# Rescheduling across the three-phase sandwich kernel: split QK weight load and interleaved V projection, retuned attention chunk placement, and a split dense matmul in the finish phase

A Trainium2 kernel in raw Bass, reviewed for correctness before it was run.

## The reference

~~~python
import numpy as np
import jax
import jax.numpy as jnp
def _softmax(x, axis=-1):
    return jax.nn.softmax(x, axis=axis)
def _gelu(x):
    return jax.nn.gelu(x, approximate=True)
def _silu(x):
    return jax.nn.silu(x)
def _sigmoid(x):
    return jax.nn.sigmoid(x)
def _layernorm(x, axis=-1, eps=1e-05):
    m = jnp.mean(x, axis=axis, keepdims=True)
    v = jnp.var(x, axis=axis, keepdims=True)
    return (x - m) / jnp.sqrt(v + eps)
def _scatter_add(tgt, idx, src, axis=0):
    return tgt.at[idx].add(src)
def _segment_sum(src, seg, n):
    return jax.ops.segment_sum(src, seg, n)
kernel_name = 'mk_sandwich_d1_jaxref_r4_9863d5'
def setup_inputs(seed: int=0):
    np.random.seed(seed)
    _w = jnp.asarray
    def _L0_attn_setup():
        import jax, jax.numpy as jnp
        import numpy as np
        HIDDEN = 1024
        N_HEADS = 32
        N_KV = 8
        HEAD_DIM = HIDDEN // N_HEADS
        Q_PER_KV = N_HEADS // N_KV
        SEQ = 512
        ROPE_BASE = 1000000.0
        POS_SCALE = 1.0
        SM_SCALE = 1.0 / HEAD_DIM
        BLOCK = 64
        LOCAL_BLOCKS = 16
        VERT_STRIDE = 8
        def _blocksparse_mask(seq_len):
            nb = seq_len // BLOCK
            qb = np.arange(nb)[:, None]
            kb = np.arange(nb)[None, :]
            bmask = (kb <= qb) & ((qb - kb < LOCAL_BLOCKS) | ((kb + 1) % VERT_STRIDE == 0))
            emask = np.kron(bmask, np.ones((BLOCK, BLOCK), dtype=bool))
            i = np.arange(seq_len)
            emask &= i[:, None] >= i[None, :]
            return jnp.asarray(emask)
        def _rope(x, cos, sin):
            x1, x2 = jnp.split(x, 2, axis=-1)
            rot = jnp.concatenate([-x2, x1], axis=-1)
            return x * cos[None, :, None, :] + rot * sin[None, :, None, :]
        key = jax.random.key(seed)
        k1, k2, k3, k4, k5 = jax.random.split(key, 5)
        qkv_out = (N_HEADS + 2 * N_KV) * HEAD_DIM
        return {'hidden_states': jax.random.normal(k1, (1, SEQ, HIDDEN), dtype=jnp.float32), 'w_qkv': jax.random.normal(k2, (qkv_out, HIDDEN), dtype=jnp.float32) * 0.02, 'b_qkv': jnp.zeros((qkv_out,), dtype=jnp.float32), 'w_dense': jax.random.normal(k3, (HIDDEN, HIDDEN), dtype=jnp.float32) * 0.02, 'b_dense': jnp.zeros((HIDDEN,), dtype=jnp.float32)}
    _L0_attn_in = _L0_attn_setup()
    def _L0_ffn_setup():
        import jax, jax.numpy as jnp
        import numpy as np
        NUM_EXPERTS = 8
        TOP_K = 2
        RANK = 16
        LORA_ALPHA = 32
        SCALING = LORA_ALPHA / RANK
        key = jax.random.key(seed)
        ks = jax.random.split(key, 6)
        B, S, D_IN, D_OUT = (4, 512, 1024, 1024)
        x = jax.random.normal(ks[0], (B, S, D_IN), dtype=jnp.float32)
        W_base = jax.random.normal(ks[1], (D_OUT, D_IN), dtype=jnp.float32) * 0.02
        b_base = jax.random.normal(ks[2], (D_OUT,), dtype=jnp.float32) * 0.02
        W_router = jax.random.normal(ks[3], (NUM_EXPERTS, D_IN), dtype=jnp.float32) * 0.02
        A = jax.random.normal(ks[4], (NUM_EXPERTS, RANK, D_IN), dtype=jnp.float32) * 0.02
        Bm = jax.random.normal(ks[5], (D_OUT, RANK), dtype=jnp.float32) * 0.02
        Bm = jnp.broadcast_to(Bm, (NUM_EXPERTS, D_OUT, RANK)) * jnp.arange(1, NUM_EXPERTS + 1, dtype=jnp.float32)[:, None, None] * 0.2
        return {'x': x, 'W_base': W_base, 'b_base': b_base, 'W_router': W_router, 'A': A, 'B': Bm}
    _L0_ffn_in = _L0_ffn_setup()
    _d = {'L0_attn_hidden_states': _L0_attn_in['hidden_states'], 'L0_attn_w_qkv': _L0_attn_in['w_qkv'], 'L0_attn_b_qkv': _L0_attn_in['b_qkv'], 'L0_attn_w_dense': _L0_attn_in['w_dense'], 'L0_attn_b_dense': _L0_attn_in['b_dense'], 'L0_ffn_W_base': _L0_ffn_in['W_base'], 'L0_ffn_b_base': _L0_ffn_in['b_base'], 'L0_ffn_W_router': _L0_ffn_in['W_router'], 'L0_ffn_A': _L0_ffn_in['A'], 'L0_ffn_B': _L0_ffn_in['B']}
    _x0 = _d['L0_attn_hidden_states']
    _d['L0_attn_hidden_states'] = jax.random.normal(jax.random.fold_in(jax.random.key(seed), 1), (2, 2048, 1024), dtype=_x0.dtype)
    del _x0
    return _d
def reference(L0_attn_hidden_states, L0_attn_w_qkv, L0_attn_b_qkv, L0_attn_w_dense, L0_attn_b_dense, L0_ffn_W_base, L0_ffn_b_base, L0_ffn_W_router, L0_ffn_A, L0_ffn_B):
    def _L0_attn_ref(hidden_states, w_qkv, b_qkv, w_dense, b_dense):
        import jax, jax.numpy as jnp
        import numpy as np
        HIDDEN = 1024
        N_HEADS = 32
        N_KV = 8
        HEAD_DIM = HIDDEN // N_HEADS
        Q_PER_KV = N_HEADS // N_KV
        SEQ = 512
        ROPE_BASE = 1000000.0
        POS_SCALE = 1.0
        SM_SCALE = 1.0 / HEAD_DIM
        BLOCK = 64
        LOCAL_BLOCKS = 16
        VERT_STRIDE = 8
        def _blocksparse_mask(seq_len):
            nb = seq_len // BLOCK
            qb = np.arange(nb)[:, None]
            kb = np.arange(nb)[None, :]
            bmask = (kb <= qb) & ((qb - kb < LOCAL_BLOCKS) | ((kb + 1) % VERT_STRIDE == 0))
            emask = np.kron(bmask, np.ones((BLOCK, BLOCK), dtype=bool))
            i = np.arange(seq_len)
            emask &= i[:, None] >= i[None, :]
            return jnp.asarray(emask)
        def _rope(x, cos, sin):
            x1, x2 = jnp.split(x, 2, axis=-1)
            rot = jnp.concatenate([-x2, x1], axis=-1)
            return x * cos[None, :, None, :] + rot * sin[None, :, None, :]
        B, S, _ = hidden_states.shape
        qkv = jnp.einsum('bsh,oh->bso', hidden_states, w_qkv) + b_qkv
        qkv = qkv.reshape(B, S, N_KV, Q_PER_KV + 2, HEAD_DIM)
        q = qkv[:, :, :, :Q_PER_KV].reshape(B, S, N_HEADS, HEAD_DIM)
        k = qkv[:, :, :, Q_PER_KV]
        v = qkv[:, :, :, Q_PER_KV + 1]
        inv_freq = 1.0 / ROPE_BASE ** (jnp.arange(0, HEAD_DIM, 2, dtype=jnp.float32) / HEAD_DIM)
        t = jnp.arange(S, dtype=jnp.float32) * POS_SCALE
        freqs = jnp.outer(t, inv_freq)
        emb = jnp.concatenate([freqs, freqs], axis=-1)
        cos, sin = (jnp.cos(emb), jnp.sin(emb))
        q = _rope(q, cos, sin)
        k = _rope(k, cos, sin)
        k = jnp.repeat(k, Q_PER_KV, axis=2)
        v = jnp.repeat(v, Q_PER_KV, axis=2)
        mask = _blocksparse_mask(S)
        scores = jnp.einsum('bqhd,bkhd->bhqk', q, k) * SM_SCALE
        scores = jnp.where(mask[None, None], scores, jnp.finfo(scores.dtype).min)
        probs = jax.nn.softmax(scores, axis=-1)
        ctx = jnp.einsum('bhqk,bkhd->bqhd', probs, v).reshape(B, S, HIDDEN)
        out = jnp.einsum('bsh,oh->bso', ctx, w_dense) + b_dense
        return out
    def _L0_ffn_ref(x, W_base, b_base, W_router, A, B):
        import jax, jax.numpy as jnp
        import numpy as np
        NUM_EXPERTS = 8
        TOP_K = 2
        RANK = 16
        LORA_ALPHA = 32
        SCALING = LORA_ALPHA / RANK
        bs, seq, d_in = x.shape
        T = bs * seq
        xf = x.reshape(T, d_in)
        base = xf @ W_base.T + b_base
        logits = xf @ W_router.T
        rw, sel = jax.lax.top_k(logits, TOP_K)
        rw = jax.nn.softmax(rw, axis=-1)
        onehot = jax.nn.one_hot(sel, NUM_EXPERTS, dtype=rw.dtype)
        w = jnp.einsum('tk,tke->te', rw, onehot)
        h = jnp.einsum('td,erd->ter', xf, A)
        lora = jnp.einsum('ter,te,eor->to', h, w, B) * SCALING
        return (base + lora).reshape(bs, seq, -1)
    x = L0_attn_hidden_states
    x = x + _layernorm(_L0_attn_ref(_layernorm(x, axis=-1), L0_attn_w_qkv, L0_attn_b_qkv, L0_attn_w_dense, L0_attn_b_dense), axis=-1)
    x = x + _layernorm(_L0_ffn_ref(_layernorm(x, axis=-1), L0_ffn_W_base, L0_ffn_b_base, L0_ffn_W_router, L0_ffn_A, L0_ffn_B), axis=-1)
    return x
_drawn_inputs = setup_inputs
def setup_inputs(seed=0):
    import zlib
    import numpy as np
    out = dict(_drawn_inputs(seed))
    spreads = {'L0_attn_b_qkv': (0.0, 0.1), 'L0_attn_b_dense': (0.0, 0.1)}
    factors = {'L0_ffn_b_base': 3.226}
    for name, (base, spread) in spreads.items():
        noise = np.random.default_rng([zlib.crc32(name.encode()), seed]).standard_normal(out[name].shape)
        drawn = base * np.exp(spread * noise) if base else spread * noise
        out[name] = jnp.asarray(drawn.astype(out[name].dtype))
    for name, factor in factors.items():
        out[name] = (out[name] * factor).astype(out[name].dtype)
    return out
~~~

## The kernel before

This version passed the check below.

Parts that the change does not touch are left out, as marked.

~~~python
from contextlib import ExitStack
import numpy as np
import concourse.bass as bass
from concourse import mybir
F32 = mybir.dt.float32
F32R = mybir.dt.float32r
BF16 = mybir.dt.bfloat16
ALU = mybir.AluOpType
ACT = mybir.ActivationFunctionType
AX = mybir.AxisListType
P = 128
BATCH, SEQ, HID = 2, 2048, 1024
HEADS, GROUPS = 32, 8
HD = HID // HEADS
QPG = HEADS // GROUPS
EXPERTS, RANK = 8, 16
ER = EXPERTS * RANK
KC = HID // P
TG = 512
NTG = BATCH * SEQ // TG
TPG = TG // P
UPB = SEQ // TG
QK_TILES = GROUPS + GROUPS * HD // P
BLOCK, LOCAL, VERT = 64, 16, 8
BPT = P // BLOCK
LT = LOCAL // BPT
EPS = 1e-5
SM_SCALE = 1.0 / HD
NEG = -1.0e30
CREDIT = 16
# ... lines 31 to 45 left out
def steps_of(unit):
# ... lines 47 to 49 left out
    for key in range(0, last + 1):
# ... lines 51 to 54 left out
        end = mid
        if first <= key + LT <= last:
            end = mid + (P if edge_is_vertical(key + LT) else BLOCK)
        if (BPT * key + 2) % VERT == 0 and has_vertical(last) and key + LT < last:
            end = TG
        if end > start:
            steps.append((key, start, mid, end))
    steps.sort(key=lambda s: (s[0] != first, s[0]))
    assert steps[0][1] == 0 and steps[0][2] == TG
    return steps
def bank_width(tile, seg):
    width = max_segments(tile)[seg][1]
    return width + BLOCK if seg == 0 and has_vertical(tile) else width
SLOTS = 6
def interleave(steps, chunks):
    LEAD, MARGIN, FIXED_STEP, FIXED_CHUNK = 0.42, 0.008, 150, 130
    places, now = [], 0
    for u in range(UPB):
        for s, (_, start, _, end) in enumerate(steps[u]):
            span = end - start + FIXED_STEP
            places += [(now + span * slot / SLOTS, u, s, slot) for slot in range(SLOTS)]
            now += span
    cost = [bank_width(u * TPG + tl, seg) + FIXED_CHUNK for u in range(UPB) for tl, _, seg in chunks[u]]
    order = [(u, c) for u in range(UPB) for c in range(len(chunks[u]))]
    slots = [[[[] for _ in range(SLOTS)] for _ in steps[u]] for u in range(UPB)]
    rows = [{} for _ in range(UPB)]
    both = [(time - now, u, s, slot, True) for time, u, s, slot in places] + [(*p, False) for p in places]
    first, spent, at = [], 0, -1
    taken = []
    for (u, c), width in zip(order, cost):
        time = (spent / sum(cost) - LEAD) * now
        spent += width
        at = next(i for i, p in enumerate(both) if i > at and p[0] >= time and i not in taken)
        _, pu, ps, slot, wrap = both[at]
        slots[pu][ps][slot].append((u + (UPB if wrap else 0), c))
        if c == len(chunks[u]) - 1:
            row = next(i for i, p in enumerate(both) if p[0] >= both[at][0] + MARGIN * now
                       and p[3] == 0 and p[2] + 1 < len(steps[p[1]]))
            taken += [row, row + 1]
            _, pu, ps, _, row_wrap = both[row]
# ... lines 95 to 108 left out
    for unit, count in reversed(turned):
        at = [i for i, e in enumerate(first) if e[0] == "chunk" and base[e[1]] + e[2] == count]
        first.insert(at[0] if at else len(first), ("row", unit, count))
    return slots, rows, first
def project(nc, x, w_qk, b_qk, w_v, b_v, rope, ident, q_hi, q_lo, k_hi, k_lo, v_out):
    with ExitStack() as ctx:
        sb = lambda name, shape, dt=F32: ctx.enter_context(nc.sbuf_tensor(name, shape, dt))
        ps = lambda name: ctx.enter_context(nc.psum_tensor(name, [P, 512], F32))
        sem = lambda name: ctx.enter_context(nc.semaphore(name))
        wqk = sb("wqk", [P, KC, QK_TILES * P])
        wv = sb("wv", [P, KC, GROUPS * HD])
        bqk = sb("bqk", [P, QK_TILES])
        bv = sb("bv", [P, GROUPS * HD])
        idn = sb("idn_p", [P, P])
        xin = sb("xin", [P, TPG, HID])
        stats = sb("stats_p", [P, TPG, 2, 6])
# ... lines 125 to 128 left out
        xn = [sb(f"xn{i}", [P, HID]) for i in range(2)]
        x_t = [sb(f"x_t{i}", [P, KC, TG]) for i in range(2)]
        cos_sin = [sb(f"cos_sin{i}", [P, 2, TG]) for i in range(2)]
        raw = [sb(f"raw{i}", [P, TG]) for i in range(2)]
        swapped = [sb(f"swapped{i}", [P, TG]) for i in range(2)]
        with_cos = [sb(f"with_cos{i}", [P, TG]) for i in range(2)]
        with_sin = [sb(f"with_sin{i}", [P, TG]) for i in range(2)]
        turned = [sb(f"turned{i}", [P, TG]) for i in range(2)]
        hi = [sb(f"hi{i}", [P, TG], F32R) for i in range(2)]
        lo = [sb(f"lo{i}", [P, TG], F32R) for i in range(2)]
        v_sb = [sb(f"v_sb{i}", [P, GROUPS * HD]) for i in range(2)]
        ps_t = [ps(f"ps_t{i}") for i in range(2)]
        ps_qk = [ps(f"ps_qk{i}") for i in range(4)]
        ps_v = [ps(f"ps_v{i}") for i in range(2)]
        passed = sem("passed_p")
        weights_in = sem("weights_in")
        consts_in = sem("consts_in")
        wv_in = sem("wv_in")
        x_in = [sem(f"x_in{t}") for t in range(TPG)]
        rope_in = [sem(f"rope_in{i}") for i in range(2)]
        stats_done = sem("stats_done")
        aggr_done = sem("aggr_done")
        eps_done = sem("eps_done")
        rstd_done = sem("rstd_done")
        xn_done = sem("xn_done")
        tr_done = sem("tr_done")
        xt_done = sem("xt_done")
        qk_done = sem("qk_done")
        raw_done = sem("raw_done")
        swap_done = sem("swap_done")
        cos_done = sem("cos_done")
        sin_done = sem("sin_done")
        turned_done = sem("turned_done")
        hi_done = sem("hi_done")
        lo_done = sem("lo_done")
        vps_done = sem("vps_done")
        v_done = sem("v_done")
        qk_stored = [sem(f"qk_stored{i}") for i in range(2)]
        v_stored = [sem(f"v_stored{i}") for i in range(2)]
        def x_tile(n, t):
            return x[bass.ds((n * TPG + t) * P, P), :]
        def table_loads(n, j):
            return (n - j) * 8 + 16
        NORM_AT = [1, 3, 5, 7]
        MOVE_AT = [2, 4, 6, 8]
        LAST = NTG - 1
        def loop_groups(eng, body):
            with eng.Fori(0, NTG // 2 - 1) as i:
                for j in range(2):
                    body(i * 2 + j, j, False)
            for j in range(2):
                body(NTG - 2 + j, j, j == 1)
        block = ctx.enter_context(nc.Block())
        @block.sync
        def _(sp):
            for i in range(2):
                sp.sem_inc(qk_stored[i], CREDIT * 4)
                sp.sem_inc(v_stored[i], CREDIT)
            sp.dma_start(idn[:], ident).then_inc(consts_in, 16)
            for t in range(TPG):
                sp.dma_start(xin[:, t, :], x_tile(0, t)).then_inc(x_in[t], 16)
            sp.dma_start(bqk[:], b_qk).then_inc(consts_in, 16)
            sp.dma_start(bv[:], b_v.partition_broadcast(P)).then_inc(consts_in, 16)
            for k in range(KC):
                sp.dma_start(wqk[:, k, :], w_qk[k * P:(k + 1) * P, :]).then_inc(weights_in, 16)
            sp.dma_start(cos_sin[0][:], rope[0]).then_inc(rope_in[0], 16)
            sp.dma_start(wv[:], w_v.rearrange("(k p) n -> p k n", p=P)).then_inc(wv_in, 16)
            for t in range(TPG):
                sp.wait_ge(xn_done, t + 1)
                sp.dma_start(xin[:, t, :], x_tile(1, t)).then_inc(x_in[t], 16)
            def body(n, j, last):
                if not last:
                    sp.dma_start(cos_sin[1 - j][:], rope[bass.ds(n + 1, 1)].rearrange("o p a s -> (o p) a s")
                                 ).then_inc(rope_in[1 - j], 16)
                for r in range(QK_TILES):
                    m = n * QK_TILES + r
                    sp.wait_ge(lo_done, m + 1 + CREDIT)
                    for part, (dq, dk) in ((hi, (q_hi, k_hi)), (lo, (q_lo, k_lo))):
                        if r < GROUPS:
                            dst = dq[bass.ds(n * GROUPS + r, 1)].rearrange("o p s -> (o p) s")
                        else:
                            dst = dk[bass.ds(n * 2 + (r - GROUPS), 1)].rearrange("o p s -> (o p) s")
                        sp.dma_start(dst.bitcast(F32), part[r % 2][:].bitcast(F32)
                                     ).then_inc(qk_stored[r % 2], 16)
                    if r in MOVE_AT and not last and not (isinstance(n, int) and n + 2 > LAST):
                        t = MOVE_AT.index(r)
                        sp.wait_ge(xn_done, (n + 1) * TPG + t + 1)
                        sp.dma_start(xin[:, t, :], x_tile(n + 2, t)).then_inc(x_in[t], 16)
                for t in range(TPG):
                    sp.wait_ge(v_done, n * TPG + t + 1 + CREDIT)
                    sp.dma_start(v_out[bass.ds((n * TPG + t) * P, P), :], v_sb[t % 2][:]
                                 ).then_inc(v_stored[t % 2], 16)
            loop_groups(sp, body)
            for i in range(2):
                sp.wait_ge(qk_stored[i], CREDIT * 4 + NTG * QK_TILES * 16)
                sp.wait_ge(v_stored[i], CREDIT + NTG * TPG // 2 * 16)
        @block.gpsimd
        def _(pool):
            pool.sem_inc(sin_done, CREDIT)
            pool.memset(minus_half[:], -0.5).then_inc(rstd_done, 1)
            def group_rstd(n):
                pool.wait_ge(eps_done, n + 1)
                if isinstance(n, int) and n == 0:
                    pool.wait_ge(rstd_done, 1)
                pool.tensor_tensor(rstd[:], var_eps[:], minus_half[:], ALU.pow).then_inc(rstd_done, 1)
            group_rstd(0)
            def body(n, j, last):
                pool.wait_ge(rope_in[j], table_loads(n, j))
                if not last:
                    group_rstd(n + 1)
                for r in range(QK_TILES):
                    m = n * QK_TILES + r
                    pool.wait_ge(swap_done, m + 1)
                    pool.wait_ge(turned_done, m - 1 + CREDIT)
                    pool.tensor_tensor(with_sin[r % 2][:], swapped[r % 2][:], cos_sin[j][:, 1, :],
                                       ALU.mult).then_inc(sin_done, 1)
            loop_groups(pool, body)
        @block.scalar
        def _(act):
            act.sem_inc(raw_done, CREDIT)
            act.sem_inc(xt_done, CREDIT)
            def move(n, t, buf):
                for half in range(2):
                    act.wait_ge(tr_done, (n * TPG + t) * 2 + half + 1)
                    act.activation(x_t[buf][:, half * 4:half * 4 + 4, t * P:(t + 1) * P],
                                   ps_t[half][:].rearrange("p (k s) -> p k s", k=4),
                                   ACT.Copy).then_inc(xt_done, 1)
# ... lines 256 to 258 left out
            def body(n, j, last):
                def split_hi(r):
                    m = n * QK_TILES + r
                    act.wait_ge(turned_done, m + 1 + CREDIT)
                    act.wait_ge(qk_stored[r % 2], (n * (QK_TILES // 2) + r // 2) * 32 + CREDIT * 4)
                    act.activation(hi[r % 2][:], turned[r % 2][:], ACT.Copy,
                                   scale=SM_SCALE if r < GROUPS else 1.0).then_inc(hi_done, 1)
                for r in range(QK_TILES + 2):
                    if r < QK_TILES:
                        m = n * QK_TILES + r
                        act.wait_ge(qk_done, m + 1)
                        act.wait_ge(cos_done, m - 1 + CREDIT)
                        act.activation(raw[r % 2][:], ps_qk[(j * QK_TILES + r) % 4][:], ACT.Identity,
                                       bias=bqk[:, r:r + 1]).then_inc(raw_done, 1)
                    if r >= 2:
                        split_hi(r - 2)
                    if r in MOVE_AT and not last:
                        move(n + 1, MOVE_AT.index(r), 1 - j)
            loop_groups(act, body)
        @block.vector
        def _(dve):
            dve.sem_inc(turned_done, CREDIT)
            dve.sem_inc(lo_done, CREDIT)
            dve.sem_inc(cos_done, CREDIT)
            dve.sem_inc(v_done, CREDIT)
            def group_stats(n):
                for t in range(TPG):
# ... lines 286 to 294 left out
                dve.wait_ge(aggr_done, n + 1)
                dve.tensor_scalar(var_eps[:], mean_var[:, :, 1], EPS, None, ALU.add).then_inc(eps_done, 1)
            def normalise(n, t):
                if t == 0:
                    dve.wait_ge(rstd_done, n + 2)
                if not (isinstance(n, int) and n == 0 and t < 2):
                    dve.wait_ge(tr_done, (n * TPG + t - 1) * 2)
                dve.tensor_scalar(xn[t % 2][:], xin[:, t, :], mean_var[:, t, 0:1], rstd[:, t:t + 1],
# ... lines 303 to 307 left out
            def body(n, j, last):
                dve.wait_ge(rope_in[j], table_loads(n, j))
                if not last:
                    group_stats(n + 1)
                for r in range(QK_TILES + 3):
                    if r < QK_TILES:
                        m = n * QK_TILES + r
                        dve.wait_ge(raw_done, m + 1 + CREDIT)
                        dve.wait_ge(sin_done, m - 1 + CREDIT)
# ... lines 317 to 319 left out
                        dve.wait_ge(turned_done, m - 1 + CREDIT)
                        dve.tensor_tensor(with_cos[r % 2][:], raw[r % 2][:], cos_sin[j][:, 0, :],
                                          ALU.mult).then_inc(cos_done, 1)
                    if r >= 3:
                        q = r - 3
                        dve.wait_ge(hi_done, n * QK_TILES + q + 1)
                        dve.scalar_tensor_tensor(lo[q % 2][:], turned[q % 2][:],
                                                 SM_SCALE if q < GROUPS else 1.0,
                                                 hi[q % 2][:].bitcast(F32), op0=ALU.mult,
                                                 op1=ALU.subtract).then_inc(lo_done, 1)
                    if 1 <= r <= QK_TILES:
                        m = n * QK_TILES + r - 1
                        dve.wait_ge(cos_done, m + 1 + CREDIT)
                        dve.wait_ge(sin_done, m + 1 + CREDIT)
                        dve.wait_ge(lo_done, m - 1 + CREDIT)
                        dve.tensor_tensor(turned[(r - 1) % 2][:], with_cos[(r - 1) % 2][:],
                                          with_sin[(r - 1) % 2][:], ALU.add).then_inc(turned_done, 1)
                    if r in NORM_AT and not last:
                        normalise(n + 1, NORM_AT.index(r))
                for t in range(TPG):
                    dve.wait_ge(vps_done, n * TPG + t + 1)
                    dve.wait_ge(v_stored[t % 2], (n * 2 + t // 2) * 16 + CREDIT)
                    dve.tensor_tensor(v_sb[t % 2][:], ps_v[t % 2][:, 0:GROUPS * HD], bv[:],
                                      ALU.add).then_inc(v_done, 1)
            loop_groups(dve, body)
        @block.tensor
        def _(pe):
            def transposes(n, t):
                pe.wait_ge(xn_done, n * TPG + t + 1)
                for half in range(2):
                    pe.wait_ge(xt_done, (n * TPG + t - 1) * 2 + half + 1 + CREDIT)
                    for c in range(4):
                        k = half * 4 + c
                        last = pe.transpose(ps_t[half][:, c * P:(c + 1) * P],
                                            xn[t % 2][:, k * P:(k + 1) * P], idn[:])
                    last.then_inc(tr_done, 1)
            pe.wait_ge(consts_in, 48)
            for t in range(TPG):
                transposes(0, t)
            pe.wait_ge(weights_in, KC * 16)
            pe.wait_ge(wv_in, 16)
            def body(n, j, last):
                pe.wait_ge(xt_done, (n + 1) * TPG * 2 + CREDIT)
                for r in range(QK_TILES):
                    m = n * QK_TILES + r
                    pe.wait_ge(raw_done, m - 3 + CREDIT)
                    for k in range(KC):
                        mm = pe.matmul(ps_qk[(j * QK_TILES + r) % 4][:], wqk[:, k, r * P:(r + 1) * P],
                                       x_t[j][:, k, :], start=(k == 0), stop=(k == KC - 1))
                    mm.then_inc(qk_done, 1)
                    if r in MOVE_AT and not last:
                        transposes(n + 1, MOVE_AT.index(r))
                for t in range(TPG):
                    pe.wait_ge(v_done, n * TPG + t - 1 + CREDIT)
                    for k in range(KC):
                        mm = pe.matmul(ps_v[t % 2][:, 0:GROUPS * HD], x_t[j][:, k, t * P:(t + 1) * P],
                                       wv[:, k, :], start=(k == 0), stop=(k == KC - 1))
                    mm.then_inc(vps_done, 1)
            loop_groups(pe, body)
def attend(nc, masks, ident, q_hi, q_lo, k_hi, k_lo, v_in, o_out, sum_out, finish_weights):
    STEPS = [steps_of(u) for u in range(UPB)]
    NS = [len(s) for s in STEPS]
    CHUNKS = [[(tl, h, c) for h in range(QPG) for tl in range(TPG)
               for c in range(len(max_segments(u * TPG + tl)))] for u in range(UPB)]
    NCH = [len(c) for c in CHUNKS]
    UNITS = 2 * UPB
    step0 = [sum(NS[w % UPB] for w in range(u)) for u in range(UNITS + 1)]
    chunk0 = [sum(NCH[w % UPB] for w in range(u)) for u in range(UNITS + 1)]
    fixes = [[s for s in STEPS[u] if s[0] >= u * TPG or s[3] > s[2]] for u in range(UPB)]
    fix0 = [sum(len(fixes[w % UPB]) * QPG for w in range(u)) for u in range(UNITS + 1)]
    BODY_STEPS, BODY_CHUNKS, BODY_FIXES = step0[-1], chunk0[-1], fix0[-1]
    assert BODY_STEPS % 2 == 0 and all(n % 2 == 0 for n in NCH)
    BODIES = BATCH * GROUPS // 2
    with ExitStack() as ctx:
        sb = lambda name, shape, dt=F32: ctx.enter_context(nc.sbuf_tensor(name, shape, dt))
        ps = lambda name: ctx.enter_context(nc.psum_tensor(name, [P, 512], F32))
        sem = lambda name: ctx.enter_context(nc.semaphore(name))
# ... lines 397 to 403 left out
        o_sb = [sb(f"o_sb{i}", [P, 2, TG]) for i in range(2)]
        idn = sb("idn_a", [P, P])
        idn_bf = sb("idn_bf", [P, P], BF16)
        mask_f = sb("mask_f", [P, P + BLOCK])
# ... lines 408 to 437 left out
        def load_q(sp, n, u):
            b, g = body_groups(n)
            blk = (b * UPB + u % UPB) * GROUPS + g + u // UPB
            for part, src in ((0, q_hi), (1, q_hi), (2, q_lo)):
                sp.dma_start(qp[u % 4][part * HD:(part + 1) * HD].bitcast(F32),
                             src[bass.ds(blk, 1)].rearrange("o (h d) s -> (o d) h s", h=QPG).bitcast(F32)
                             ).then_inc(q_in[u % 4], 16)
        def load_kv(sp, n, j):
            b, g = body_groups(n)
            for part, src in ((0, k_hi), (1, k_lo), (2, k_hi)):
                sp.dma_start(kp[j][part * HD:(part + 1) * HD].rearrange("d (n s) -> d n s", n=UPB).bitcast(F32),
                             src.rearrange("(n g) d s -> n g d s", g=GROUPS)[bass.ds(b * UPB, UPB), bass.ds(g + j, 1)]
                             .rearrange("n o d s -> (o d) n s").bitcast(F32)
                             ).then_inc(k_in[j], 16)
# ... lines 452 to 469 left out
        def _(sp):
            for i in range(2):
                sp.sem_inc(row_in[i], CREDIT)
                sp.sem_inc(o_stored[i], CREDIT)
            sp.dma_start(idn[:], ident).then_inc(consts_in, 16)
            sp.dma_start(mask_f[:], masks).then_inc(consts_in, 16)
            def put_row(u, n):
# ... lines 477 to 578 left out
        def _(dve):
            dve.sem_inc(reduced, CREDIT)
            dve.sem_inc(neg_done, CREDIT)
            dve.wait_ge(consts_in, 32)
            dve.tensor_copy(idn_bf[:], idn[:]).then_inc(consts_bf, 1)
            dve.tensor_copy(mask_bf[:], mask_f[:]).then_inc(consts_bf, 1)
            for j in range(2):
# ... lines 586 to 610 left out
        def _(pe):
            pe.sem_inc(scores_done, CREDIT)
            pe.sem_inc(pv_done, CREDIT)
            def chunk(u, c, n, row_unit):
# ... lines 615 to 643 left out
                if diag:
                    mm = pe.matmul(bank[:, width - P:width], idn_bf[:], mask_bf[:, 0:P],
                                   start=False, stop=True)
                mm.then_inc(chunk_done, 1)
            def turn_row(u, n, count, last):
                pe.wait_ge(neg_done, n * UNITS + u + 1 + CREDIT)
# ... lines 650 to 663 left out
            def context(u, s, h, n):
# ... lines 665 to 678 left out
                if h % 2:
                    mm.then_inc(pv_done, 1)
            pe.wait_ge(consts_bf, 2)
            pe.wait_ge(ones_set, 4)
# ... lines 683 to 720 left out
def finish(nc, weights, x, b_dense, b_base, rev_index, ident, o_in, sum_in, inv_dram, out):
    w_dense, w_base, w_ra, b_lora = weights
    with ExitStack() as ctx:
        sb = lambda name, shape, dt=F32: ctx.enter_context(nc.sbuf_tensor(name, shape, dt))
        ps = lambda name, width=512: ctx.enter_context(nc.psum_tensor(name, [P, width], F32))
        sem = lambda name: ctx.enter_context(nc.semaphore(name))
# ... lines 727 to 780 left out
        NT = NTG * TPG
# ... lines 782 to 789 left out
        def _(sp):
            sp.dma_start(inv[0][:].rearrange("p k s -> p (k s)"),
                         sum_in.rearrange("b h s -> (b h s)").rearrange("(p n) -> p n", p=P)
                         ).then_inc(sums_in, 16)
            sp.dma_start(idn[:], ident).then_inc(consts_in, 16)
            sp.dma_start(bd[:], b_dense.partition_broadcast(P)).then_inc(consts_in, 16)
            sp.dma_start(bb[:], b_base.partition_broadcast(P)).then_inc(consts_in, 16)
# ... lines 797 to 801 left out
            def load(n, t):
# ... lines 803 to 807 left out
                for h in range(QPG):
                    sp.dma_start(inv[i][h * HD:(h + 1) * HD],
                                 inv_dram[bass.ds(n * GROUPS, GROUPS), h, cols].partition_broadcast(HD)
                                 ).then_inc(inv_loaded[i], 16)
                sp.dma_start(xt[i][:], x[bass.ds((n * TPG + t) * P, P), :]).then_inc(x_loaded[i], 16)
            load(0, 0)
            load(0, 1)
            def body(n, t, rest):
                if rest >= 2:
                    sp.wait_ge(dense_done, n * TPG + t + 1)
                    sp.wait_ge(x1_done, n * TPG + t + 1)
                    load(n, t + 2)
# ... lines 820 to 826 left out
        def _(pool):
# ... lines 828 to 837 left out
            root(1, 0, 0)
            def body(n, t, rest):
                if rest >= 1:
                    root(0, n, t + 1)
# ... lines 842 to 849 left out
        def _(act):
# ... lines 851 to 857 left out
            affine(0, a_sb, y_sb, 0, 0, y_done)
            def body(n, t, rest):
                i = t % 2
                for half_ in range(2):
                    act.wait_ge(x2_turned, (n * TPG + t) * 2 + half_ + 1)
                    act.activation(x2_t[i][:, half_ * 4:half_ * 4 + 4, :],
                                   ps_x[half_][:].rearrange("p (k s) -> p k s", k=4), ACT.Copy
                                   ).then_inc(x2_moved, 1)
                act.wait_ge(gap_done, n * TPG + t + 1)
                act.activation(expo[i][:], gap[i][:], ACT.Exp).then_inc(expo_done, 1)
                act.wait_ge(hwt_turned, n * TPG + t + 1)
                act.activation(hw_t[i][:], ps_h[:, 0:P], ACT.Copy).then_inc(hwt_done, 1)
                if rest >= 1:
                    affine(0, a_sb, y_sb, n, t + 1, y_done)
# ... lines 872 to 875 left out
        def _(dve):
# ... lines 877 to 898 left out
            def divide(n, t):
# ... lines 900 to 902 left out
                dve.wait_ge(inv_loaded[i], (n * 2 + t // 2 + 1) * 64)
                dve.tensor_tensor(ctx_t[i][:], ctx_t[i][:], inv[i][:], ALU.mult).then_inc(ctx_done, 1)
            def evacuate_dense(n, t):
                n, t = n + t // TPG, t % TPG
                dve.wait_ge(dense_done, n * TPG + t + 1)
                dve.tensor_tensor(a_sb[t % 2][:], ps_d[:], bd[:], ALU.add).then_inc(a_done, 1)
            def attention_norms(n, t, links):
                n, t = n + t // TPG, t % TPG
                i, tile = t % 2, n * TPG + t
                dve.wait_ge(a_done, tile + 1 + CREDIT)
                norm_stats(0, a_sb[i], i, links)
                norm_shift(0, i, tile)
                dve.wait_ge(y_done, tile + 1)
                dve.wait_ge(x_loaded[i], (n * 2 + t // 2 + 1) * 16)
                dve.wait_ge(out_done, tile - 1 + CREDIT)
                dve.tensor_tensor(x1[i][:], y_sb[i][:], xt[i][:], ALU.add).then_inc(x1_done, 1)
                dve.wait_ge(x1_done, tile + 1)
                norm_stats(1, x1[i], i, links)
# ... lines 921 to 923 left out
            def router(n, t):
# ... lines 925 to 935 left out
                link(dve.scalar_tensor_tensor(logits[i][:], first[i][:], -3.0e38, logits[i][:],
                                              op0=ALU.mult, op1=ALU.add), n)
                one_hot(second, logits[i][:], top[i][:, 1:2])
                dve.tensor_tensor(gap[i][:], top[i][:, 1:2], top[i][:, 0:1], ALU.subtract
                                  ).then_inc(gap_done, 1)
                dve.wait_ge(expo_done, n * TPG + t + 1)
                link(dve.tensor_scalar(half[i][:], expo[i][:], 1.0, 0.5, ALU.add, ALU.mult), n)
                link(dve.reciprocal(w1[i][:], half[i][:]), n)
                link(dve.tensor_tensor(w2[i][:], w1[i][:], expo[i][:], ALU.mult), n)
                link(dve.tensor_scalar(comb[i][:], first[i][:], w1[i][:], None, ALU.mult), n)
                link(dve.scalar_tensor_tensor(comb[i][:], second[i][:], w2[i][:], comb[i][:],
                                              op0=ALU.mult, op1=ALU.add), n)
                dve.tensor_tensor(hw[i][:].rearrange("p (e r) -> p e r", r=RANK),
                                  ps_ra[:, EXPERTS:EXPERTS + ER].rearrange("p (e r) -> p e r", r=RANK),
                                  comb[i][:].unsqueeze(2).to_broadcast([P, EXPERTS, RANK]),
                                  ALU.mult).then_inc(hw_done, 1)
            def ffn_norm(n, t):
                i, tile = t % 2, n * TPG + t
                dve.wait_ge(ffn_done, tile + 1)
                dve.wait_ge(z_done, tile - 1 + CREDIT)
                dve.tensor_tensor(f_sb[i][:], ps_f[:], bb[:], ALU.add).then_inc(f_done, 1)
                dve.wait_ge(f_done, tile + 1 + CREDIT)
                norm_stats(2, f_sb[i], i, n)
                norm_shift(2, i, tile)
            LINKS_PER_BODY = TPG * (3 * 2 + 14)
# ... lines 961 to 967 left out
            attention_norms(0, 0, None)
            def body(n, t, rest):
                if t == 0:
                    count[0] = 0
                router(n, t)
                if rest >= 1:
                    evacuate_dense(n, t + 1)
                if rest >= 2:
                    divide(n, t + 2)
                if rest >= 1:
                    attention_norms(n, t + 1, n)
                ffn_norm(n, t)
                assert t < TPG - 1 or rest == 0 or count[0] == LINKS_PER_BODY, count
            loop_tiles(dve, body)
        @block.tensor
        def _(pe):
            def dense(n, t):
                n, t = n + t // TPG, t % TPG
                i, tile = t % 2, n * TPG + t
                pe.wait_ge(ctx_done, tile + 1)
                pe.wait_ge(a_done, tile + CREDIT)
                for half_ in range(2):
                    for k in range(KC):
                        mm = pe.matmul(ps_d[:, half_ * 512:(half_ + 1) * 512], ctx_t[i][:, k, :],
                                       w_dense[:, k, half_ * 512:(half_ + 1) * 512],
                                       start=(k == 0), stop=(k == KC - 1))
                mm.then_inc(dense_done, 1)
            pe.wait_ge(consts_in, 64)
            dense(0, 0)
            def body(n, t, rest):
                i, tile = t % 2, n * TPG + t
                if rest >= 1:
                    dense(n, t + 1)
                pe.wait_ge(xn2_done, tile + 1)
                for half_ in range(2):
                    pe.wait_ge(x2_moved, (tile - 1) * 2 + half_ + 1 + CREDIT)
                    for c in range(4):
                        k = half_ * 4 + c
                        mm = pe.transpose(ps_x[half_][:, c * P:(c + 1) * P],
                                          xn2[i][:, k * P:(k + 1) * P], idn[:])
                    mm.then_inc(x2_turned, 1)
                pe.wait_ge(x2_moved, tile * 2 + 2 + CREDIT)
                for k in range(KC):
                    mm = pe.matmul(ps_ra[:, 0:EXPERTS + ER], x2_t[i][:, k, :], w_ra[:, k, :],
                                   start=(k == 0), stop=(k == KC - 1))
                mm.then_inc(ra_done, 1)
                pe.wait_ge(f_done, tile + CREDIT)
                for half_ in range(2):
                    for k in range(KC):
                        pe.matmul(ps_f[:, half_ * 512:(half_ + 1) * 512], x2_t[i][:, k, :],
                                  w_base[:, k, half_ * 512:(half_ + 1) * 512],
                                  start=(k == 0), stop=False)
                pe.wait_ge(hw_done, tile + 1)
                pe.transpose(ps_h[:, 0:P], hw[i][:], idn[:]).then_inc(hwt_turned, 1)
                pe.wait_ge(hwt_done, tile + 1 + CREDIT)
                for half_ in range(2):
                    mm = pe.matmul(ps_f[:, half_ * 512:(half_ + 1) * 512], hw_t[i][:],
                                   b_lora[:, half_ * 512:(half_ + 1) * 512], start=False, stop=True)
                mm.then_inc(ffn_done, 1)
            loop_tiles(pe, body)
def build(nc, x, w_qk, b_qk, w_v, b_v, w_dense, b_dense, w_base, b_base, w_ra, b_lora, rope, ident,
          masks, rev_index, out):
    kept = lambda name, shape, dt: nc.dram_tensor(name, shape, dt, kind="Internal").ap()
    q_hi, q_lo = (kept(f"q_{k}", [NTG * GROUPS, QPG * HD, TG], F32R) for k in ("hi", "lo"))
    k_hi, k_lo = (kept(f"k_{k}", [NTG * GROUPS, HD, TG], F32R) for k in ("hi", "lo"))
    v_all = kept("v_all", [BATCH * SEQ, GROUPS * HD], F32)
    o_all = kept("o_all", [NTG * GROUPS, QPG * HD, TG], F32)
    sums = kept("sums", [NTG * GROUPS, QPG, TG], F32)
    inv_sums = kept("inv_sums", [NTG * GROUPS, QPG, TG], F32)
    k_tiles = [k.rearrange("(a g) d s -> a (g d) s", g=P // HD) for k in (k_hi, k_lo)]
    project(nc, x, w_qk, b_qk, w_v, b_v, rope, ident, q_hi, q_lo, k_tiles[0], k_tiles[1], v_all)
    with ExitStack() as ctx:
        sb = lambda name, shape: ctx.enter_context(nc.sbuf_tensor(name, shape, F32))
        wd, wb = sb("wd", [P, KC, HID]), sb("wb", [P, KC, HID])
        wra, bl = sb("wra", [P, KC, EXPERTS + ER]), sb("bl", [P, HID])
        loads = []
        for dst, src in ((wd, w_dense), (wb, w_base), (wra, w_ra)):
            loads += [(dst[:, k, :], src[k * P:(k + 1) * P, :]) for k in range(KC)]
        loads.append((bl[:], b_lora))
        attend(nc, masks, ident, q_hi, q_lo, k_hi, k_lo, v_all, o_all, sums, loads)
        finish(nc, (wd, wb, wra, bl), x, b_dense, b_base, rev_index, ident, o_all, sums, inv_sums, out)
def rope_table():
# ... lines 1050 to 1055 left out
    table = np.stack([np.tile(cos.T, (P // HD, 1)), np.tile(sin.T, (P // HD, 1))], axis=1)
    table = table.reshape(P, 2, UPB, TG).transpose(2, 0, 1, 3)
    return np.ascontiguousarray(np.tile(table, (BATCH, 1, 1, 1)).astype(np.float32))
def kernel(L0_attn_hidden_states, L0_attn_w_qkv, L0_attn_b_qkv, L0_attn_w_dense, L0_attn_b_dense,
# ... lines 1060 to 1062 left out
    arr = np.asarray
    w = arr(L0_attn_w_qkv).reshape(GROUPS, QPG + 2, HD, HID)
    b = arr(L0_attn_b_qkv).reshape(GROUPS, QPG + 2, HD)
    w_qk = np.concatenate([w[:, :QPG].reshape(-1, HID), w[:, QPG].reshape(-1, HID)]).T
    b_qk = np.concatenate([b[:, :QPG].reshape(-1), b[:, QPG].reshape(-1)]).reshape(QK_TILES, P).T
    lora_a = arr(L0_ffn_A).reshape(ER, HID)
    masks = np.zeros((P, P + BLOCK), np.float32)
    masks[:, :P][np.triu_indices(P, 1)] = NEG
    masks[P // 2:, P:] = NEG
    given = {
        "x": arr(L0_attn_hidden_states).reshape(BATCH * SEQ, HID),
        "w_qk": w_qk,
        "b_qk": b_qk,
        "w_v": w[:, QPG + 1].reshape(-1, HID).T,
        "b_v": b[:, QPG + 1].reshape(-1),
        "w_dense": arr(L0_attn_w_dense).T,
        "b_dense": arr(L0_attn_b_dense),
        "w_base": arr(L0_ffn_W_base).T,
        "b_base": arr(L0_ffn_b_base),
        "w_ra": np.concatenate([arr(L0_ffn_W_router), lora_a]).T,
        "b_lora": arr(L0_ffn_B).transpose(0, 2, 1).reshape(ER, HID),
        "rope": rope_table(),
        "ident": np.eye(P, dtype=np.float32),
        "masks": masks,
# ... lines 1087 to 1090 left out
    aps = [nc.dram_tensor(f"{k}_dram", v.shape, F32, kind="ExternalInput").ap() for k, v in given.items()]
    out = nc.dram_tensor("out_dram", [BATCH * SEQ, HID], F32, kind="ExternalOutput").ap()
# ... lines 1093 to 1096 left out
~~~

## The change

The change removes idle time on the tensor engine. In `project`, the QK weights arrive as five column blocks with a semaphore each, so matmuls start once the first block lands, and the four V tiles of a group are spread among the QK tiles instead of forming a tail. In `attend`, the two constants that place row-max chunks ahead of their unit are retuned. In `finish`, the last three dense matmuls move behind the `xn2` transposes, and the `hw` transpose moves into the base matmuls, so that PE has work while other engines respond.

~~~diff
--- before.py
+++ after.py
@@ -66,9 +66,9 @@
     width = max_segments(tile)[seg][1]
     return width + BLOCK if seg == 0 and has_vertical(tile) else width
 SLOTS = 6
 def interleave(steps, chunks):
-    LEAD, MARGIN, FIXED_STEP, FIXED_CHUNK = 0.42, 0.008, 150, 130
+    LEAD, MARGIN, FIXED_STEP, FIXED_CHUNK = 0.44, 0.017, 150, 130
     places, now = [], 0
     for u in range(UPB):
         for s, (_, start, _, end) in enumerate(steps[u]):
             span = end - start + FIXED_STEP
@@ -140,9 +140,9 @@
         ps_t = [ps(f"ps_t{i}") for i in range(2)]
         ps_qk = [ps(f"ps_qk{i}") for i in range(4)]
         ps_v = [ps(f"ps_v{i}") for i in range(2)]
         passed = sem("passed_p")
-        weights_in = sem("weights_in")
+        weights_in = [sem(f"weights_in{i}") for i in range(QK_TILES // 2)]
         consts_in = sem("consts_in")
         wv_in = sem("wv_in")
         x_in = [sem(f"x_in{t}") for t in range(TPG)]
         rope_in = [sem(f"rope_in{i}") for i in range(2)]
@@ -170,8 +170,11 @@
         def table_loads(n, j):
             return (n - j) * 8 + 16
         NORM_AT = [1, 3, 5, 7]
         MOVE_AT = [2, 4, 6, 8]
+        V_AT = [3, 6, 9, 9]
+        V_OUT = [5, 8, 10, 12]
+        V_STORE = [3, 6, 8, 9]
         LAST = NTG - 1
         def loop_groups(eng, body):
             with eng.Fori(0, NTG // 2 - 1) as i:
                 for j in range(2):
@@ -188,11 +191,14 @@
             for t in range(TPG):
                 sp.dma_start(xin[:, t, :], x_tile(0, t)).then_inc(x_in[t], 16)
             sp.dma_start(bqk[:], b_qk).then_inc(consts_in, 16)
             sp.dma_start(bv[:], b_v.partition_broadcast(P)).then_inc(consts_in, 16)
-            for k in range(KC):
-                sp.dma_start(wqk[:, k, :], w_qk[k * P:(k + 1) * P, :]).then_inc(weights_in, 16)
-            sp.dma_start(cos_sin[0][:], rope[0]).then_inc(rope_in[0], 16)
+            for i in range(QK_TILES // 2):
+                cols = slice(i * 2 * P, (i + 1) * 2 * P)
+                sp.dma_start(wqk[:, :, cols], w_qk[:, cols].rearrange("(k p) n -> p k n", p=P)
+                             ).then_inc(weights_in[i], 16)
+                if i == 0:
+                    sp.dma_start(cos_sin[0][:], rope[0]).then_inc(rope_in[0], 16)
             sp.dma_start(wv[:], w_v.rearrange("(k p) n -> p k n", p=P)).then_inc(wv_in, 16)
             for t in range(TPG):
                 sp.wait_ge(xn_done, t + 1)
                 sp.dma_start(xin[:, t, :], x_tile(1, t)).then_inc(x_in[t], 16)
@@ -213,12 +219,12 @@
                     if r in MOVE_AT and not last and not (isinstance(n, int) and n + 2 > LAST):
                         t = MOVE_AT.index(r)
                         sp.wait_ge(xn_done, (n + 1) * TPG + t + 1)
                         sp.dma_start(xin[:, t, :], x_tile(n + 2, t)).then_inc(x_in[t], 16)
-                for t in range(TPG):
-                    sp.wait_ge(v_done, n * TPG + t + 1 + CREDIT)
-                    sp.dma_start(v_out[bass.ds((n * TPG + t) * P, P), :], v_sb[t % 2][:]
-                                 ).then_inc(v_stored[t % 2], 16)
+                    for t in (t for t in range(TPG) if V_STORE[t] == r):
+                        sp.wait_ge(v_done, n * TPG + t + 1 + CREDIT)
+                        sp.dma_start(v_out[bass.ds((n * TPG + t) * P, P), :], v_sb[t % 2][:]
+                                     ).then_inc(v_stored[t % 2], 16)
             loop_groups(sp, body)
             for i in range(2):
                 sp.wait_ge(qk_stored[i], CREDIT * 4 + NTG * QK_TILES * 16)
                 sp.wait_ge(v_stored[i], CREDIT + NTG * TPG // 2 * 16)
@@ -335,13 +341,14 @@
                         dve.tensor_tensor(turned[(r - 1) % 2][:], with_cos[(r - 1) % 2][:],
                                           with_sin[(r - 1) % 2][:], ALU.add).then_inc(turned_done, 1)
                     if r in NORM_AT and not last:
                         normalise(n + 1, NORM_AT.index(r))
-                for t in range(TPG):
-                    dve.wait_ge(vps_done, n * TPG + t + 1)
-                    dve.wait_ge(v_stored[t % 2], (n * 2 + t // 2) * 16 + CREDIT)
-                    dve.tensor_tensor(v_sb[t % 2][:], ps_v[t % 2][:, 0:GROUPS * HD], bv[:],
-                                      ALU.add).then_inc(v_done, 1)
+                    if r in V_OUT:
+                        t = V_OUT.index(r)
+                        dve.wait_ge(vps_done, n * TPG + t + 1)
+                        dve.wait_ge(v_stored[t % 2], (n * 2 + t // 2) * 16 + CREDIT)
+                        dve.tensor_tensor(v_sb[t % 2][:], ps_v[t % 2][:, 0:GROUPS * HD], bv[:],
+                                          ALU.add).then_inc(v_done, 1)
             loop_groups(dve, body)
         @block.tensor
         def _(pe):
             def transposes(n, t):
@@ -355,27 +362,29 @@
                     last.then_inc(tr_done, 1)
             pe.wait_ge(consts_in, 48)
             for t in range(TPG):
                 transposes(0, t)
-            pe.wait_ge(weights_in, KC * 16)
-            pe.wait_ge(wv_in, 16)
             def body(n, j, last):
                 pe.wait_ge(xt_done, (n + 1) * TPG * 2 + CREDIT)
                 for r in range(QK_TILES):
                     m = n * QK_TILES + r
+                    if r % 2 == 0:
+                        pe.wait_ge(weights_in[r // 2], 16)
                     pe.wait_ge(raw_done, m - 3 + CREDIT)
                     for k in range(KC):
                         mm = pe.matmul(ps_qk[(j * QK_TILES + r) % 4][:], wqk[:, k, r * P:(r + 1) * P],
                                        x_t[j][:, k, :], start=(k == 0), stop=(k == KC - 1))
                     mm.then_inc(qk_done, 1)
                     if r in MOVE_AT and not last:
                         transposes(n + 1, MOVE_AT.index(r))
-                for t in range(TPG):
-                    pe.wait_ge(v_done, n * TPG + t - 1 + CREDIT)
-                    for k in range(KC):
-                        mm = pe.matmul(ps_v[t % 2][:, 0:GROUPS * HD], x_t[j][:, k, t * P:(t + 1) * P],
-                                       wv[:, k, :], start=(k == 0), stop=(k == KC - 1))
-                    mm.then_inc(vps_done, 1)
+                    for t in (t for t in range(TPG) if V_AT[t] == r):
+                        if r == V_AT[0]:
+                            pe.wait_ge(wv_in, 16)
+                        pe.wait_ge(v_done, n * TPG + t - 1 + CREDIT)
+                        for k in range(KC):
+                            mm = pe.matmul(ps_v[t % 2][:, 0:GROUPS * HD], x_t[j][:, k, t * P:(t + 1) * P],
+                                           wv[:, k, :], start=(k == 0), stop=(k == KC - 1))
+                        mm.then_inc(vps_done, 1)
             loop_groups(pe, body)
 def attend(nc, masks, ident, q_hi, q_lo, k_hi, k_lo, v_in, o_out, sum_out, finish_weights):
     STEPS = [steps_of(u) for u in range(UPB)]
     NS = [len(s) for s in STEPS]
@@ -980,46 +989,51 @@
                 assert t < TPG - 1 or rest == 0 or count[0] == LINKS_PER_BODY, count
             loop_tiles(dve, body)
         @block.tensor
         def _(pe):
-            def dense(n, t):
+            def dense(n, t, a, z):
                 n, t = n + t // TPG, t % TPG
                 i, tile = t % 2, n * TPG + t
-                pe.wait_ge(ctx_done, tile + 1)
-                pe.wait_ge(a_done, tile + CREDIT)
-                for half_ in range(2):
-                    for k in range(KC):
-                        mm = pe.matmul(ps_d[:, half_ * 512:(half_ + 1) * 512], ctx_t[i][:, k, :],
-                                       w_dense[:, k, half_ * 512:(half_ + 1) * 512],
-                                       start=(k == 0), stop=(k == KC - 1))
-                mm.then_inc(dense_done, 1)
+                if a == 0:
+                    pe.wait_ge(ctx_done, tile + 1)
+                    pe.wait_ge(a_done, tile + CREDIT)
+                for half_, k in ((j // KC, j % KC) for j in range(a, z)):
+                    mm = pe.matmul(ps_d[:, half_ * 512:(half_ + 1) * 512], ctx_t[i][:, k, :],
+                                   w_dense[:, k, half_ * 512:(half_ + 1) * 512],
+                                   start=(k == 0), stop=(k == KC - 1))
+                if z == 2 * KC:
+                    mm.then_inc(dense_done, 1)
+            LATE = 3
             pe.wait_ge(consts_in, 64)
-            dense(0, 0)
+            dense(0, 0, 0, 2 * KC)
             def body(n, t, rest):
                 i, tile = t % 2, n * TPG + t
                 if rest >= 1:
-                    dense(n, t + 1)
+                    dense(n, t + 1, 0, 2 * KC - LATE)
                 pe.wait_ge(xn2_done, tile + 1)
                 for half_ in range(2):
                     pe.wait_ge(x2_moved, (tile - 1) * 2 + half_ + 1 + CREDIT)
                     for c in range(4):
                         k = half_ * 4 + c
                         mm = pe.transpose(ps_x[half_][:, c * P:(c + 1) * P],
                                           xn2[i][:, k * P:(k + 1) * P], idn[:])
                     mm.then_inc(x2_turned, 1)
+                if rest >= 1:
+                    dense(n, t + 1, 2 * KC - LATE, 2 * KC)
                 pe.wait_ge(x2_moved, tile * 2 + 2 + CREDIT)
                 for k in range(KC):
                     mm = pe.matmul(ps_ra[:, 0:EXPERTS + ER], x2_t[i][:, k, :], w_ra[:, k, :],
                                    start=(k == 0), stop=(k == KC - 1))
                 mm.then_inc(ra_done, 1)
                 pe.wait_ge(f_done, tile + CREDIT)
                 for half_ in range(2):
                     for k in range(KC):
+                        if half_ == 1 and k == KC - LATE:
+                            pe.wait_ge(hw_done, tile + 1)
+                            pe.transpose(ps_h[:, 0:P], hw[i][:], idn[:]).then_inc(hwt_turned, 1)
                         pe.matmul(ps_f[:, half_ * 512:(half_ + 1) * 512], x2_t[i][:, k, :],
                                   w_base[:, k, half_ * 512:(half_ + 1) * 512],
                                   start=(k == 0), stop=False)
-                pe.wait_ge(hw_done, tile + 1)
-                pe.transpose(ps_h[:, 0:P], hw[i][:], idn[:]).then_inc(hwt_turned, 1)
                 pe.wait_ge(hwt_done, tile + 1 + CREDIT)
                 for half_ in range(2):
                     mm = pe.matmul(ps_f[:, half_ * 512:(half_ + 1) * 512], hw_t[i][:],
                                    b_lora[:, half_ * 512:(half_ + 1) * 512], start=False, stop=True)
~~~

## The check

The check is the build for the chip, then a run in the instruction-level simulator with its race detector on. The run must end, and the outputs must be finite and agree with the reference within bounds. The ways it can end:

A. it passes
B. a data race: two accesses to the same memory (SBUF, PSUM or DRAM) that nothing orders, a PSUM bank conflict among them
C. a semaphore race: a wait that different increments can meet, or an increment or clear that is not ordered with a wait and can change what the wait sees
D. deadlock or hang: instructions wait on each other for ever, whether the build finds the cycle, the simulator stops, or the run times out
E. NaN or inf turns up in an output or on the way
F. wrong values: finite, but they differ from the reference by more than the check allows
G. a read of memory that was never written or still holds another tile's data, or an access out of bounds
H. the build refuses the kernel: no space, an operand or instruction that the hardware rules do not allow, or a check of the builder such as low-precision accumulation
I. the chip stops the program with an error

## The review, before the run

**QK weights.** `QK_TILES` is 10, so there are five semaphores, each raised once by one DMA of 16. Block `i` covers columns `2iP..2(i+1)P`. PE waits `weights_in[r // 2]` at every even `r`, and the odd `r` uses the same block. The wait stays satisfied on later trips. The five destinations interleave per partition but share no byte. `wv_in` is awaited at `r == 3`, before the first use of `wv`. `consts_in >= 48` still precedes everything on PE, so users of `bqk` and `bv` keep that ordering through `qk_done` and `vps_done`.

**V tiles, PE against DVE.** PE writes `ps_v[t % 2]` at r = 3, 6, 9, 9, and DVE drains at r = 5, 8, 10, 12. DVE runs r = 0..12, so all four drains happen.
- For t=0 and t=1, `v_done >= n*4+t-1+16` asks for tiles 2 and 3 of the previous group, drained at DVE 10 and 12 of that group.
- For t=2, PE at r=9 needs DVE r=5, which needs the PE r=3 result and `raw` 5.
- For t=3, PE needs DVE r=8, which needs PE r=6 and `raw` 8. PE has issued QK tile 9 by then, so there is no cycle.
- `normalise` comes before the drain at DVE r=5, so the PE r=6 transposes are not held up by the drain.

**V stores.** SP stores at r = 3, 6, 8, 9, after waiting `lo_done` of that r, which DVE produces at r+3 = 6, 9, 11, 12. Drains at 5, 8, 10, 12 come no later. At DVE 12, `lo` 9 is issued before the V drain.
- DVE's `v_stored` wait at r=10 needs the SP r=3 store, and the one at r=12 needs the SP r=6 store. Both hang only on earlier DVE work (6 and 9).
- `hi` 9 needs `qk_stored` from SP r=7, which is also earlier.
- Each `v_stored` semaphore has one DMA in flight, and the totals still match the final waits.

**Reuse in `project`.** `x_t[j]` is rewritten by moves for group n+2. Those wait on transposes that PE issues after all V matmuls of group n. `cos_sin[1-j]` is reloaded after SP saw `lo` 9 of the previous group, so both table readers have finished. PSUM is 2+4+2 banks, with one tensor per bank.

**Dense split in `finish`.** `LATE = 3` gives matmuls 0..12 and then 13..15, so half 1 pauses after k=4. Only `ps_x` transposes intervene, in a different PSUM tensor, so the open group's written bits survive. `start` is set only at k=0, and `dense_done` is raised only at z=16. The `a_done` wait at a=0 protects `ps_d` for both pieces. `ctx_t[i]` is reloaded only after `dense_done`.

The new dependency is that dense(t+1) finishes after `xn2_done` of tile t. That comes from `attention_norms(n, t)`, which DVE runs in its body t-1 and which needs dense(t) but not dense(t+1). `x2_moved` of tile t-1 comes from ACT body t-1. No cycle appears.

**The `hw` transpose.** `hw_done` needs `ra_done`, which PE raised earlier in the body, and `expo` from ACT, which needs `x2_turned`. Neither depends on the remaining base matmuls. `ps_h` is free because PE waited `hwt_done` for the previous tile. This transpose already sat inside the open `ps_f` group before the change.

**Attention schedule.** This place deserves the least trust, because parts of `interleave` and its consumers are not visible. With rough shares, chunks for units 0..3 end near -0.34, -0.10, 0.23 and 0.56 of a group. Their steps start at 0, 0.10, 0.34 and 0.66. A row adds 0.017 plus up to about one step (roughly 0.035) and still lands before its unit. Unit 2's next chunks begin near 0.90, after its steps end near 0.66, so the four `qp` buffers suffice. Row 3 lands near 0.61, before unit 4's chunks end near 0.66. The row's `count` is computed rather than fixed, which should absorb the larger margin.

**Numerics.** Accumulation order per output is unchanged. No new buffer is read before it is written.

Chances: A 0.88, B 0.03, C 0.01, D 0.04, E 0.005, F 0.015, G 0.005, H 0.01, I 0.005.

Forecast: A.

## The result

The version passed the check.

## Which parts matter

Each of these was run through the same check:

- the change without its part at lines 365 to 377 (from `pe.wait_ge(raw_done, m - 3 + CREDIT)`) of the kernel before: failed with a data race ("RaceCondition: Single-core race (core 0) / READ(wqk) without proper synchronization with prior op WRITE(wqk) that updates weights_in0 to 16, but this READ only waited on weights_in0 >= 0. The prior op is SDMA packets on HWDGE queue of SP (qSPDynamicHW) engines 0,1,2,3,4,5,6,7,8,9,10,11,12,13,14,15 (#7 on engine 0). / Prior Instruction I-63 :  SP DMACopy out=[dt.float32@wqk_set:[[10240, 128], [1280, 8], [1, 256]]] in=[dt.float32@w_qk_dram_set:[[1280, 128], [163840, 8], [1, 256]]] queue=qSPDynamicHW mode=Copy oob_is_err=True cce_op=AluOpType.bypass single_")

## Why

**QK weights.** The SP loads write `wqk` in five column blocks, each ending in `).then_inc(weights_in[i], 16)`. PE reads block `r // 2` only after `pe.wait_ge(weights_in[r // 2], 16)`, taken at each even `r`. The odd `r` follows on the same engine and uses the same block.

The run with a part left out shows that this wait is load-bearing. It removed the part starting at the `raw_done` wait, but the up-front `pe.wait_ge(weights_in, KC * 16)` was still gone. The race detector reported that the read of `wqk` "only waited on weights_in0 >= 0". The named write covers 256 columns in each of eight chunks, so the new SP loads were still there. The two edits to the waits therefore belong together.

Another slip would be one semaphore for all five blocks with waits of 16, 32 and so on. The Trainium skill's DMA page says early completions of a later transfer can fill such a count. That variant was not run.

**V values.** `wv` is guarded by `pe.wait_ge(wv_in, 16)` at `r == V_AT[0]`, which is 3. The later V tiles follow in PE order.

Each `ps_v` buffer goes from PE to DVE through `vps_done` and back through `v_done`. At PE r=9, tiles 2 and 3 need the drains of tiles 0 and 1, which DVE does at r=5 and r=8. Those drains need PE's V matmuls at r=3 and r=6, both earlier in PE order.

**V stores.** DVE at r=10 waits for the store of tile 0 before it overwrites `v_sb[0]`. SP issues that store at r=3, after `lo` 3, which DVE made at r=6. The chain points backwards in DVE order.

Suppose SP had kept its four stores after the whole `r` loop. It would first need `lo` 9. DVE makes `lo` 9 at r=12, behind its own r=10 wait for the tile 0 store, so the two engines would stop. By this count `V_STORE[0]` may be 7 at most, because at r=10 DVE makes `lo` 7 before the V drain; it is 3. This too was not run.

**Dense split.** Pieces 0..12 and 13..15 share the `a_done` wait taken at `a == 0`. `start=(k == 0)` is true only for `j` 0 and 8, and `dense_done` rises only under `if z == 2 * KC:`. Between the pieces PE writes only `ps_x`. The skill's PSUM page says that opening a group clears written bits within its own bank, so the partial sum in `ps_d` stays open.

Raising `dense_done` in both pieces would let DVE evacuate an unfinished `ps_d` and would double the count.

**The `hw` transpose.** `hw_done` depends on `ra_done`, which PE raises before the base matmuls, so waiting for it inside them closes no cycle. The LoRA matmuls still wait for `hwt_done`. Had the `hw_done` wait been moved ahead of the `ra` matmuls, PE would have waited for its own later instruction.

**Attention.** Only `LEAD` and `MARGIN` change. The full run shows that the resulting schedule builds, ends and gives right values.

**Not settled.** The single partial run speaks only for the PE waits in `project`. Its error was the `wqk` race, so it does not say whether PE's old V tail, left in place without its `wv_in` wait, would also have hung or raced on `wv`. Nothing tests the dense split, the `hw` move or the two constants on their own, nor how far the constants could move before the schedule fails.

## On a chip

The pass does not show that PE idles less or that the kernel is faster on a chip. The skill's TensorE page says the array clock depends on recent activity in a free-running window, so the gain from the new order has to be measured there; no chip run is shown.

## The review in hindsight

The forecast of A was right. For `project`, the deciding step was "PE waits `weights_in[r // 2]` at every even `r`, and the odd `r` uses the same block". The partial run shows that this wait is needed: with the removed part gone, the read of `wqk` raced with its load.

The trace of V drains and stores by `r` is what rules out a hang over the V tiles from the code. Which of `lo` 9 or the V drain comes first at DVE r=12 does not decide it, because that drain needs PE's V matmuls at r=9 and SP's store at r=6, and neither needs `lo` 9. The review named the attention schedule as least trusted and offered rough shares for it. The full pass agrees, but no run isolates that part, so the shares themselves stay unconfirmed.

## What to carry to other kernels

When one up-front wait is split into waits per block, check that every read has its own block's wait before it on the reading engine. The partial run above shows that dropping the old wait without the new ones is a data race. Where a wait must pick out one of several DMAs in flight, give each its own semaphore, because partial completions of a later transfer can fill a shared count.
